# Paced issue of the later embedding gathers on the Pool queue

A Trainium2 kernel in raw Bass, reviewed for correctness before it was run.

## The reference

~~~python
import numpy as np
import jax
import jax.numpy as jnp
def _softmax(x, axis=-1):
    return jax.nn.softmax(x, axis=axis)
def _gelu(x):
    return jax.nn.gelu(x, approximate=True)
def _silu(x):
    return jax.nn.silu(x)
def _sigmoid(x):
    return jax.nn.sigmoid(x)
def _layernorm(x, axis=-1, eps=1e-05):
    m = jnp.mean(x, axis=axis, keepdims=True)
    v = jnp.var(x, axis=axis, keepdims=True)
    return (x - m) / jnp.sqrt(v + eps)
def _scatter_add(tgt, idx, src, axis=0):
    return tgt.at[idx].add(src)
def _segment_sum(src, seg, n):
    return jax.ops.segment_sum(src, seg, n)
kernel_name = 'mk_dlrm_tower_d1_rec_r8_26dd7d'
def setup_inputs(seed: int=0):
    np.random.seed(seed)
    _w = jnp.asarray
    def _rec_inputs():
        import jax
        import jax.numpy as jnp
        _tk = jax.random.key(seed)
        ids = jnp.stack([jax.random.randint(jax.random.fold_in(_tk, 200 + f), (512,), 0, v, jnp.int32) for f, v in enumerate([1250, 1250, 12500, 1000, 1000, 1250, 125000, 1250, 1000, 1250, 1000, 1000, 1250, 12500, 1000, 1250, 12500, 1000, 12500, 1000, 1000, 12500, 12500, 12500, 1000, 1000])], axis=1)
        tbl_0 = 0.05 * jax.random.normal(jax.random.fold_in(_tk, 500 + 0), (1250, 128), jnp.float32)
        tbl_1 = 0.05 * jax.random.normal(jax.random.fold_in(_tk, 500 + 1), (1250, 128), jnp.float32)
        tbl_2 = 0.05 * jax.random.normal(jax.random.fold_in(_tk, 500 + 2), (12500, 128), jnp.float32)
        tbl_3 = 0.05 * jax.random.normal(jax.random.fold_in(_tk, 500 + 3), (1000, 128), jnp.float32)
        tbl_4 = 0.05 * jax.random.normal(jax.random.fold_in(_tk, 500 + 4), (1000, 128), jnp.float32)
        tbl_5 = 0.05 * jax.random.normal(jax.random.fold_in(_tk, 500 + 5), (1250, 128), jnp.float32)
        tbl_6 = 0.05 * jax.random.normal(jax.random.fold_in(_tk, 500 + 6), (125000, 128), jnp.float32)
        tbl_7 = 0.05 * jax.random.normal(jax.random.fold_in(_tk, 500 + 7), (1250, 128), jnp.float32)
        tbl_8 = 0.05 * jax.random.normal(jax.random.fold_in(_tk, 500 + 8), (1000, 128), jnp.float32)
        tbl_9 = 0.05 * jax.random.normal(jax.random.fold_in(_tk, 500 + 9), (1250, 128), jnp.float32)
        tbl_10 = 0.05 * jax.random.normal(jax.random.fold_in(_tk, 500 + 10), (1000, 128), jnp.float32)
        tbl_11 = 0.05 * jax.random.normal(jax.random.fold_in(_tk, 500 + 11), (1000, 128), jnp.float32)
        tbl_12 = 0.05 * jax.random.normal(jax.random.fold_in(_tk, 500 + 12), (1250, 128), jnp.float32)
        tbl_13 = 0.05 * jax.random.normal(jax.random.fold_in(_tk, 500 + 13), (12500, 128), jnp.float32)
        tbl_14 = 0.05 * jax.random.normal(jax.random.fold_in(_tk, 500 + 14), (1000, 128), jnp.float32)
        tbl_15 = 0.05 * jax.random.normal(jax.random.fold_in(_tk, 500 + 15), (1250, 128), jnp.float32)
        tbl_16 = 0.05 * jax.random.normal(jax.random.fold_in(_tk, 500 + 16), (12500, 128), jnp.float32)
        tbl_17 = 0.05 * jax.random.normal(jax.random.fold_in(_tk, 500 + 17), (1000, 128), jnp.float32)
        tbl_18 = 0.05 * jax.random.normal(jax.random.fold_in(_tk, 500 + 18), (12500, 128), jnp.float32)
        tbl_19 = 0.05 * jax.random.normal(jax.random.fold_in(_tk, 500 + 19), (1000, 128), jnp.float32)
        tbl_20 = 0.05 * jax.random.normal(jax.random.fold_in(_tk, 500 + 20), (1000, 128), jnp.float32)
        tbl_21 = 0.05 * jax.random.normal(jax.random.fold_in(_tk, 500 + 21), (12500, 128), jnp.float32)
        tbl_22 = 0.05 * jax.random.normal(jax.random.fold_in(_tk, 500 + 22), (12500, 128), jnp.float32)
        tbl_23 = 0.05 * jax.random.normal(jax.random.fold_in(_tk, 500 + 23), (12500, 128), jnp.float32)
        tbl_24 = 0.05 * jax.random.normal(jax.random.fold_in(_tk, 500 + 24), (1000, 128), jnp.float32)
        tbl_25 = 0.05 * jax.random.normal(jax.random.fold_in(_tk, 500 + 25), (1000, 128), jnp.float32)
        _rk = jax.random.fold_in(_tk, 7)
        r_dense_features = -0.000520686 + 1.00062 * jax.random.normal(jax.random.fold_in(_rk, 101), (512, 128), jnp.float32)
        W_top1 = 0.0405887 * jax.random.normal(jax.random.fold_in(_tk, 801), (607, 512), jnp.float32)
        W_top2 = 0.0441942 * jax.random.normal(jax.random.fold_in(_tk, 802), (512, 256), jnp.float32)
        W_top3 = 0.0625 * jax.random.normal(jax.random.fold_in(_tk, 803), (256, 1), jnp.float32)
        b_top1 = jnp.zeros((512,), jnp.float32)
        b_top2 = jnp.zeros((256,), jnp.float32)
        return (r_dense_features, ids, tbl_0, tbl_1, tbl_2, tbl_3, tbl_4, tbl_5, tbl_6, tbl_7, tbl_8, tbl_9, tbl_10, tbl_11, tbl_12, tbl_13, tbl_14, tbl_15, tbl_16, tbl_17, tbl_18, tbl_19, tbl_20, tbl_21, tbl_22, tbl_23, tbl_24, tbl_25, W_top1, b_top1, W_top2, b_top2, W_top3)
    r_dense_features, ids, tbl_0, tbl_1, tbl_2, tbl_3, tbl_4, tbl_5, tbl_6, tbl_7, tbl_8, tbl_9, tbl_10, tbl_11, tbl_12, tbl_13, tbl_14, tbl_15, tbl_16, tbl_17, tbl_18, tbl_19, tbl_20, tbl_21, tbl_22, tbl_23, tbl_24, tbl_25, W_top1, b_top1, W_top2, b_top2, W_top3 = _rec_inputs()
    def _L0_rec_setup():
        import jax, jax.numpy as jnp
        import numpy as np
        F = 26
        N = F + 1
        _TRIU_I, _TRIU_J = np.triu_indices(N, k=1)
        key = jax.random.key(seed)
        k1, k2 = jax.random.split(key)
        B, D = (2048, 128)
        dense_features = jax.random.normal(k1, (B, D), dtype=jnp.float32)
        sparse_features = jax.random.normal(k2, (B, F, D), dtype=jnp.float32)
        return {'dense_features': dense_features, 'sparse_features': sparse_features}
    _L0_rec_all = _L0_rec_setup()
    _L0_rec_in = {k: v for k, v in _L0_rec_all.items() if k in ()}
    del _L0_rec_all
    return {'r_dense_features': r_dense_features, 'ids': ids, 'tbl_0': tbl_0, 'tbl_1': tbl_1, 'tbl_2': tbl_2, 'tbl_3': tbl_3, 'tbl_4': tbl_4, 'tbl_5': tbl_5, 'tbl_6': tbl_6, 'tbl_7': tbl_7, 'tbl_8': tbl_8, 'tbl_9': tbl_9, 'tbl_10': tbl_10, 'tbl_11': tbl_11, 'tbl_12': tbl_12, 'tbl_13': tbl_13, 'tbl_14': tbl_14, 'tbl_15': tbl_15, 'tbl_16': tbl_16, 'tbl_17': tbl_17, 'tbl_18': tbl_18, 'tbl_19': tbl_19, 'tbl_20': tbl_20, 'tbl_21': tbl_21, 'tbl_22': tbl_22, 'tbl_23': tbl_23, 'tbl_24': tbl_24, 'tbl_25': tbl_25, 'W_top1': W_top1, 'b_top1': b_top1, 'W_top2': W_top2, 'b_top2': b_top2, 'W_top3': W_top3}
def reference(r_dense_features, ids, tbl_0, tbl_1, tbl_2, tbl_3, tbl_4, tbl_5, tbl_6, tbl_7, tbl_8, tbl_9, tbl_10, tbl_11, tbl_12, tbl_13, tbl_14, tbl_15, tbl_16, tbl_17, tbl_18, tbl_19, tbl_20, tbl_21, tbl_22, tbl_23, tbl_24, tbl_25, W_top1, b_top1, W_top2, b_top2, W_top3):
    import jax
    import jax.numpy as jnp
    def _L0_rec_ref(dense_features, sparse_features):
        import jax, jax.numpy as jnp
        import numpy as np
        F = 26
        N = F + 1
        _TRIU_I, _TRIU_J = np.triu_indices(N, k=1)
        combined = jnp.concatenate([dense_features[:, None, :], sparse_features], axis=1)
        interactions = jnp.einsum('bnd,bmd->bnm', combined, combined)
        interactions_flat = interactions[:, _TRIU_I, _TRIU_J]
        return jnp.concatenate([dense_features, interactions_flat], axis=1)
    e = jnp.stack([tbl_0[ids[:, 0]], tbl_1[ids[:, 1]], tbl_2[ids[:, 2]], tbl_3[ids[:, 3]], tbl_4[ids[:, 4]], tbl_5[ids[:, 5]], tbl_6[ids[:, 6]], tbl_7[ids[:, 7]], tbl_8[ids[:, 8]], tbl_9[ids[:, 9]], tbl_10[ids[:, 10]], tbl_11[ids[:, 11]], tbl_12[ids[:, 12]], tbl_13[ids[:, 13]], tbl_14[ids[:, 14]], tbl_15[ids[:, 15]], tbl_16[ids[:, 16]], tbl_17[ids[:, 17]], tbl_18[ids[:, 18]], tbl_19[ids[:, 19]], tbl_20[ids[:, 20]], tbl_21[ids[:, 21]], tbl_22[ids[:, 22]], tbl_23[ids[:, 23]], tbl_24[ids[:, 24]], tbl_25[ids[:, 25]]], axis=1)
    z = _L0_rec_ref(r_dense_features, e)
    z = z.reshape(z.shape[0], -1)
    h = jnp.concatenate([z, r_dense_features], axis=1)
    h = jnp.maximum(h @ W_top1 + b_top1, 0.0)
    h = jnp.maximum(h @ W_top2 + b_top2, 0.0)
    y = h @ W_top3
    return y
_drawn_inputs = setup_inputs
def setup_inputs(seed=0):
    import zlib
    import numpy as np
    out = dict(_drawn_inputs(seed))
    spreads = {'b_top1': (0.0, 0.1), 'b_top2': (0.0, 0.1)}
    factors = {}
    for name, (base, spread) in spreads.items():
        noise = np.random.default_rng([zlib.crc32(name.encode()), seed]).standard_normal(out[name].shape)
        drawn = base * np.exp(spread * noise) if base else spread * noise
        out[name] = jnp.asarray(drawn.astype(out[name].dtype))
    for name, factor in factors.items():
        out[name] = (out[name] * factor).astype(out[name].dtype)
    return out
~~~

## The kernel before

This version passed the check below.

~~~python
from contextlib import ExitStack
import numpy as np
import concourse.bass as bass
from concourse import mybir
ALU = mybir.AluOpType
ACT = mybir.ActivationFunctionType
F32 = mybir.dt.float32
F32R = mybir.dt.float32r
BF16 = mybir.dt.bfloat16
I32 = mybir.dt.int32
I16 = mybir.dt.int16
P = 128
B = 512
D = 128
F = 26
N = F + 1
NPAD = 32
RUN = 4
TILES = B // P
BANK = 512
H1, H2 = 512, 256
M1, M2 = H1 // P, H2 // P
ONEHOT_TABLES = [4, 10, 11, 19, 20, 24, 25, 3, 8, 14, 0]
VP = 125
CHUNKS = [8] * 10 + [10]
CH = max(CHUNKS)
SIZES = sorted(set(CHUNKS))
FIRST_COLUMN = {c: sum(x + 1 for x in SIZES if x < c) for c in SIZES}
ROW_COLUMNS = sum(c + 1 for c in SIZES)
BEFORE_TABLE = [sum(c - 1 for c in CHUNKS[:h]) for h in range(len(CHUNKS))]
VP_A = VP // 16 * 16
NOH = len(ONEHOT_TABLES)
TABLE_RING = 4
WORK_RING = 2
ROWS_RING = 3
GATHERED = [f for f in range(F) if f not in ONEHOT_TABLES]
SOURCES = [f + 1 for f in GATHERED]
GROUPS = [(t, SOURCES[i:i + 4]) for t in range(TILES) for i in range(0, len(SOURCES), 4)]
GROUPS[-1:] = [(TILES - 1, GROUPS[-1][1][:-1]), (TILES - 1, GROUPS[-1][1][-1:])]
AFTER_LOOKUP = [[], [], [0], [], [1], [2], [], [3], [4], [], [5]]
IN_GRAM = [6, 7]
BEFORE_GRAM = [[], [10, 11]]
AT_END = [[8, 9], [12]]
LAST = [13, 14, 15, 16]
ORDER = sum(AFTER_LOOKUP, []) + IN_GRAM
for _t in range(TILES - 2):
    ORDER += BEFORE_GRAM[_t] + AT_END[_t]
ORDER += LAST
assert ORDER == list(range(len(GROUPS)))
GROUPS_UP_TO = [sum(t <= tile for t, _ in GROUPS) for tile in range(TILES)]
WARM_UP = 14
HIGH, LOW = PARTS = range(2)
TRI = 3
TRIANGLE = []
_at = 0
for _i in range(0, N, TRI):
    TRIANGLE.append((_i, N - 1 - _i, _at))
    _at += TRI * (N - 1 - _i)
ZC = -(-_at // P)
ZUSED = _at
FIRST_COPIES = sum(at < P for _, _, at in TRIANGLE)
FIRST_ROWS = FIRST_COPIES * TRI
BY_VECTOR = len(TRIANGLE) - 2
def runs(features):
    out = []
    for slot, n in enumerate(features):
        if out and out[-1][1] + out[-1][2] == n:
            out[-1][2] += 1
        else:
            out.append([slot, n, 1])
    return out
def packed_w1(w1):
    first_row = [D + sum(N - 1 - a for a in range(i)) for i in range(N)]
    packed = np.zeros((ZC * P, H1), w1.dtype)
    for i, length, at in TRIANGLE:
        for u in range(TRI):
            left = N - 1 - (i + u)
            packed[at + u * length:at + u * length + left] = w1[first_row[i + u]:first_row[i + u] + left]
    chunks = list(packed.reshape(ZC, P, H1)) + [w1[0:D], w1[w1.shape[0] - D:]]
    return np.ascontiguousarray(np.stack(chunks, axis=1))
def build(nc, dense_by_column, ids, ids_by_table, tables, w1, w2, columns, identity, table_rows, out):
    with ExitStack() as ctx:
        def sb(name, shape, dt):
            return ctx.enter_context(nc.sbuf_tensor(name, shape, dt))
        def sem(name):
            return ctx.enter_context(nc.semaphore(name))
        ident_sb = sb("ident_sb", [P, P], F32)
        row_id = sb("row_id", [P, ROW_COLUMNS], F32)
        distance = sb("distance", [VP, B], F32)
        ident = ident_sb[:, :]
        zeros = sb("zeros", [P, BANK], BF16)
        ids_sb = sb("ids_sb", [P, TILES, F], I32)
        dense_sb = sb("dense_sb", [D, B], F32)
        rows_sb = sb("rows_sb", [P, ROWS_RING, len(GATHERED), D], F32)
        xt = sb("xt", [P, B // RUN, N, RUN], F32)
        table_sb = sb("table_sb", [VP, TABLE_RING, CH * D], F32)
        parts_sb = [sb(f"part{i}_sb", [VP, WORK_RING, CH * D], F32R) for i in PARTS]
        idrow = sb("idrow", [P, TABLE_RING, B], I16)
        onehot = sb("onehot", [VP, WORK_RING, CH, B], F32R)
        zz = sb("zz", [P, N + 1, NPAD], F32)
        z = sb("z", [P, ZC * P], F32)
        zt = sb("zt", [P, 2, ZC, P], F32)
        h1 = sb("h1", [P, 2, M1, P], F32)
        h2 = sb("h2", [P, TILES, M2, P], F32)
        w1_sb = sb("w1_sb", [P, ZC + 2, H1], F32)
        w1d = sb("w1d", [P, H1], F32)
        w2_sb = sb("w2_sb", [P, M1, H2], F32)
        columns_sb = sb("columns_sb", [P, M1 + 2 * M2], F32)
        b1_sb = columns_sb[:, 0:M1]
        b2_sb = columns_sb[:, M1:M1 + M2]
        w3_sb = columns_sb[:, M1 + M2:M1 + 2 * M2]
        y_sb = sb("y_sb", [P, P], F32)
        def bank(name, banks=1):
            return ctx.enter_context(nc.psum_tensor(name, [P, banks, BANK], F32))
        ps_a = bank("ps_a", 2)
        ps_rows = bank("ps_rows", 2)
        ps_gram = bank("ps_gram", 2)
        ps_z = bank("ps_z")
        ps_h2 = bank("ps_h2")
        SPB = NPAD // 2
        ids_landed = sem("ids_landed")
        ident_landed = sem("ident_landed")
        row_id_landed = sem("row_id_landed")
        dense_landed = sem("dense_landed")
        w1_landed = sem("w1_landed")
        layers_landed = sem("layers_landed")
        idrow_landed = [sem(f"idrow_landed{i}") for i in range(TABLE_RING)]
        table_landed = [sem(f"table_landed{i}") for i in range(TABLE_RING)]
        group_landed = [sem(f"group_landed{g}") for g in range(len(GROUPS))]
        zeros_ready = sem("zeros_ready")
        gram_zeroed = sem("gram_zeroed")
        w1d_summed = sem("w1d_summed")
        onehot_ready = sem("onehot_ready")
        last_onehot_ready = sem("last_onehot_ready")
        dense_copied = sem("dense_copied")
        distance_ready = sem("distance_ready")
        part_ready = [sem(f"part{i}_ready") for i in PARTS]
        lookup_done = sem("lookup_done")
        lookup_copied = sem("lookup_copied")
        group_turned = sem("group_turned")
        group_copied = sem("group_copied")
        gram_done = sem("gram_done")
        blocks_turned = sem("blocks_turned")
        first_chunk_packed = sem("first_chunk_packed")
        triangle_packed = sem("triangle_packed")
        z_turned = sem("z_turned")
        z_copied = sem("z_copied")
        h1_done = sem("h1_done")
        h1_low_ready = sem("h1_low_ready")
        h1_high_ready = sem("h1_high_ready")
        h2_done = sem("h2_done")
        h2_ready = sem("h2_ready")
        y_done = sem("y_done")
        y_copied = sem("y_copied")
        stored = sem("stored")
        def diagonal(i, length):
            flat, step = zz[:, :, :].rearrange("p m n -> p (m n)"), NPAD + 1
            first = i * step + 1
            return flat[:, first:first + TRI * step].rearrange("p (r l) -> p r l", r=TRI)[:, :, 0:length]
        def z_bank(t, c):
            return ps_rows[:, 0, :] if t == TILES - 1 and c == 0 else ps_z[:, 0, :]
        def h2_block(t, m):
            return ps_rows[:, 1, 0:P] if t == TILES - 1 and m == M2 - 1 else ps_h2[:, 0, m * P:(m + 1) * P]
        def y_row(t):
            return ps_h2[NPAD * t:NPAD * t + 1, 0, H2:H2 + P]
        block = ctx.enter_context(nc.Block())
        @block.sync
        def _(sp):
            def load_table(h):
                s, f = h % TABLE_RING, ONEHOT_TABLES[h]
                if h >= TABLE_RING:
                    sp.wait_ge(lookup_done, h - TABLE_RING + 1)
                sp.dma_start(idrow[:, s, :], ids_by_table[h:h + 1, :].to_broadcast([P, B])).then_inc(idrow_landed[s], 16)
                n = CHUNKS[h] * D
                rows = tables[f].rearrange("(p c) d -> p (c d)", c=CHUNKS[h])
                sp.dma_start(table_sb[0:VP_A, s, 0:n], rows[0:VP_A, :]).then_inc(table_landed[s], 16)
                sp.dma_start(table_sb[VP_A:VP, s, 0:n], rows[VP_A:VP, :]).then_inc(table_landed[s], 16)
            sp.dma_start(ids_sb[:, :, :], ids).then_inc(ids_landed, 16)
            for h in range(NOH):
                load_table(h)
            sp.dma_start(w1_sb[:, :, :], w1).then_inc(w1_landed, 16)
            sp.dma_start(w2_sb[:, :, :], w2).then_inc(layers_landed, 16)
            sp.dma_start(columns_sb[:, :], columns).then_inc(layers_landed, 16)
            sp.wait_ge(y_copied, TILES)
            sp.dma_start(out.rearrange("(t p) o -> t (o p)", p=P), y_sb[0:P:NPAD, :]).then_inc(stored, 16)
            sp.wait_ge(stored, 16)
        @block.gpsimd
        def _(pool):
            pool.wait_ge(ids_landed, 16)
            for g, (t, features) in enumerate(GROUPS):
                if t >= ROWS_RING and t != GROUPS[g - 1][0]:
                    pool.wait_ge(group_turned, GROUPS_UP_TO[t - ROWS_RING])
                for n in features:
                    f = n - 1
                    pool.indirect_dma_start(
                        rows_sb[:, t % ROWS_RING, GATHERED.index(f), :], None, tables[f],
                        bass.IndirectOffsetOnAxis(ids_sb[:, t, f:f + 1], 0),
                    ).then_inc(group_landed[g], 16)
        @block.tensor
        def _(pe):
            def lookup(h):
                w, chunks = h % WORK_RING, CHUNKS[h]
                if h >= 2:
                    pe.wait_ge(lookup_copied, h - 1)
                for part in PARTS:
                    pe.wait_ge(part_ready[part], h + 1)
                    for c in range(chunks):
                        if part == HIGH and c < chunks - 1:
                            pe.wait_ge(onehot_ready, BEFORE_TABLE[h] + c + 1)
                        elif part == HIGH:
                            pe.wait_ge(last_onehot_ready, h + 1)
                        last = pe.matmul(ps_a[:, h % 2, :], parts_sb[part][:, w, c * D:(c + 1) * D],
                                         onehot[:, w, c, :], start=(part == HIGH and c == 0),
                                         stop=(part == LOW and c == chunks - 1))
                last.then_inc(lookup_done, 1)
            def turn_group(g):
                t, features = GROUPS[g]
                if g >= 2:
                    pe.wait_ge(group_copied, g - 1)
                if g == 0:
                    pe.wait_ge(ident_landed, 16)
                pe.wait_ge(group_landed[g], 16 * len(features))
                for slot, n in enumerate(features):
                    last = pe.transpose(ps_rows[:, g % 2, slot * P:(slot + 1) * P],
                                        rows_sb[:, t % ROWS_RING, GATHERED.index(n - 1), :], ident)
                last.then_inc(group_turned, 1)
            def gram(t, half):
                if half == 0:
                    pe.wait_ge(group_copied, GROUPS_UP_TO[t])
                    pe.wait_ge(lookup_copied, NOH)
                    if t == 0:
                        pe.wait_ge(dense_copied, 1)
                        pe.wait_ge(gram_zeroed, 1)
                    else:
                        pe.wait_ge(blocks_turned, t)
                for s in range(SPB):
                    for j in range(P // NPAD):
                        b = t * P + j * NPAD + half * SPB + s
                        x = xt[:, b // RUN, :, b % RUN]
                        last = pe.matmul(ps_gram[j * NPAD:j * NPAD + N, half, s * N:(s + 1) * N], x, x,
                                         start=True, stop=True)
                if half == 1:
                    last.then_inc(gram_done, 1)
            def turn_z(t, chunks):
                if t < TILES - 1:
                    pe.wait_ge(triangle_packed, t + 1)
                elif 0 in chunks:
                    pe.wait_ge(first_chunk_packed, 1)
                else:
                    pe.wait_ge(triangle_packed, t + 2)
                if t:
                    pe.wait_ge(z_copied, t)
                for c in chunks:
                    last = pe.transpose(z_bank(t, c)[:, c * P:(c + 1) * P], z[:, c * P:(c + 1) * P], ident)
                last.then_inc(z_turned, 1)
            def layer1_dense(t):
                if t == 0:
                    pe.wait_ge(w1d_summed, 1)
                    pe.wait_ge(lookup_copied, NOH)
                else:
                    pe.wait_ge(h1_low_ready, t)
                    pe.wait_ge(h1_high_ready, t)
                for m in range(M1):
                    pe.matmul(ps_a[:, m // 2, (m % 2) * P:(m % 2 + 1) * P], w1d[:, m * P:(m + 1) * P],
                              dense_sb[:, t * P:(t + 1) * P], start=(m % 2 == 0), stop=False, skip_group_check=True)
            def layer1_pairs(t, k, chunks=range(ZC)):
                if k == 0:
                    if t == 0:
                        pe.wait_ge(w1_landed, 16)
                    pe.wait_ge(z_copied, t + 1 + (t == TILES - 1 and ZC - 1 in chunks))
                for m in range(2 * k, 2 * k + 2):
                    for c in chunks:
                        last = pe.matmul(ps_a[:, k, (m % 2) * P:(m % 2 + 1) * P], w1_sb[:, c, m * P:(m + 1) * P],
                                         zt[:, t % 2, c, :], start=False, stop=(c == ZC - 1), skip_group_check=True)
                if ZC - 1 in chunks:
                    last.then_inc(h1_done, 1)
            def layer2(t, half):
                if half == 0:
                    pe.wait_ge(layers_landed, 32)
                    if t:
                        pe.wait_ge(h2_ready, M2 * t)
                pe.wait_ge(h1_high_ready if half else h1_low_ready, t + 1)
                for k in range(half * M1 // 2, (half + 1) * M1 // 2):
                    for m in range(M2):
                        last = pe.matmul(ps_h2[:, 0, m * P:(m + 1) * P], w2_sb[:, k, m * P:(m + 1) * P], h1[:, t % 2, k, :],
                                         start=(k == 0 and m == 0), stop=(k == M1 - 1), skip_group_check=True)
                if half:
                    last.then_inc(h2_done, 1)
            def layer2_last():
                t = TILES - 1
                pe.wait_ge(y_copied, t)
                for half, ready in enumerate((h1_low_ready, h1_high_ready)):
                    pe.wait_ge(ready, t + 1)
                    for m in range(M2):
                        for k in range(half * M1 // 2, (half + 1) * M1 // 2):
                            last = pe.matmul(h2_block(t, m), w2_sb[:, k, m * P:(m + 1) * P], h1[:, t % 2, k, :],
                                             start=(k == 0), stop=(k == M1 - 1))
                        if half:
                            last.then_inc(h2_done, 1)
            def layer3(tiles):
                for k in range(M2):
                    if tiles[-1] == TILES - 1:
                        pe.wait_ge(h2_ready, M2 * (TILES - 1) + k + 1)
                    elif k == 0:
                        pe.wait_ge(h2_ready, M2 * (tiles[-1] + 1))
                    for t in tiles:
                        last = pe.matmul(y_row(t), w3_sb[:, k:k + 1], h2[:, t, k, :],
                                         start=(k == 0), stop=(k == M2 - 1))
                last.then_inc(y_done, 1)
            pe.wait_ge(zeros_ready, 1)
            for _ in range(WARM_UP):
                pe.matmul(ps_z[:, 0, :], zeros[:, 0:P], zeros[:, :], start=True, stop=True)
            for h in range(NOH):
                lookup(h)
                for g in AFTER_LOOKUP[h]:
                    turn_group(g)
            for half in range(2):
                gram(0, half)
                turn_group(IN_GRAM[half])
            layer1_dense(0)
            turn_z(0, range(ZC))
            for k in range(2):
                layer1_pairs(0, k)
            for t in range(TILES - 2):
                for g in BEFORE_GRAM[t]:
                    turn_group(g)
                for half in range(2):
                    gram(t + 1, half)
                    layer2(t, half)
                for g in AT_END[t]:
                    turn_group(g)
                layer1_dense(t + 1)
                turn_z(t + 1, range(ZC))
                for k in range(2):
                    layer1_pairs(t + 1, k)
            t = TILES - 2
            for g in LAST[:-1]:
                turn_group(g)
            layer2(t, 0)
            turn_group(LAST[-1])
            layer2(t, 1)
            t = TILES - 1
            for half in range(2):
                gram(t, half)
            layer1_dense(t)
            turn_z(t, range(1))
            layer3(range(TILES - 1))
            layer1_pairs(t, 0, range(1))
            turn_z(t, range(1, ZC))
            layer1_pairs(t, 1, range(1))
            layer1_pairs(t, 0, range(1, ZC))
            layer1_pairs(t, 1, range(1, ZC))
            layer2_last()
            layer3([t])
        @block.vector
        def _(dve):
            dve.memset(zeros[:, :], 0.0).then_inc(zeros_ready, 1)
            dve.memset(ps_gram[:, :, 0:SPB * N], 0.0).then_inc(gram_zeroed, 1)
            dve.wait_ge(row_id_landed, 16)
            def prepare_lookup(h):
                s, w = h % TABLE_RING, h % WORK_RING
                dve.wait_ge(idrow_landed[s], 16 * (h // TABLE_RING + 1))
                if h >= WORK_RING:
                    dve.wait_ge(lookup_done, h - WORK_RING + 1)
                first, n = FIRST_COLUMN[CHUNKS[h]], CHUNKS[h] * D
                for c in range(CHUNKS[h] - 1):
                    dve.tensor_scalar(onehot[:, w, c, :], idrow[0:VP, s, :],
                                      row_id[0:VP, first + c:first + c + 1], None, ALU.is_equal).then_inc(onehot_ready, 1)
                dve.wait_ge(part_ready[HIGH], h + 1)
                dve.tensor_tensor(parts_sb[LOW][:, w, 0:n], table_sb[:, s, 0:n], parts_sb[HIGH][:, w, 0:n].bitcast(F32),
                                  ALU.subtract).then_inc(part_ready[LOW], 1)
            for h in range(NOH):
                prepare_lookup(h)
            dve.memset(z[:, ZUSED:], 0.0)
            dve.wait_ge(w1_landed, 16)
            dve.tensor_tensor(w1d[:, :], w1_sb[:, ZC, :], w1_sb[:, ZC + 1, :], ALU.add).then_inc(w1d_summed, 1)
            for t in range(TILES):
                dve.wait_ge(gram_done, t + 1)
                if t:
                    dve.wait_ge(triangle_packed, t)
                blocks = ps_gram[:, :, 0:SPB * N].rearrange("p k (s m) -> p m k s", m=N)
                if t < TILES - 1:
                    dve.transpose(zz[:, 0:N, :], blocks).then_inc(blocks_turned, 1)
                    dve.wait_ge(blocks_turned, t + 1)
                else:
                    dve.transpose(zz[:, 0:FIRST_ROWS, :], blocks[:, 0:FIRST_ROWS]).then_inc(blocks_turned, 1)
                    dve.transpose(zz[:, FIRST_ROWS:N, :], blocks[:, FIRST_ROWS:N]).then_inc(blocks_turned, 1)
                    dve.wait_ge(blocks_turned, t + 2)
                if t:
                    dve.wait_ge(z_turned, t)
                for i, length, at in TRIANGLE if t < TILES - 1 else TRIANGLE[FIRST_COPIES:BY_VECTOR]:
                    last = dve.tensor_copy(
                        z[:, at:at + TRI * length].rearrange("p (r l) -> p r l", r=TRI),
                        diagonal(i, length))
                last.then_inc(triangle_packed, 1)
                dve.wait_ge(h1_done, 2 * (t + 1))
                if t == 0:
                    dve.wait_ge(layers_landed, 32)
                if t >= 2:
                    dve.wait_ge(h2_done, t - 1)
                for m in range(M1 // 2, M1):
                    last = dve.tensor_scalar(h1[:, t % 2, m, :], ps_a[:, 1, (m % 2) * P:(m % 2 + 1) * P],
                                             b1_sb[:, m:m + 1], 0.0, ALU.add, ALU.max)
                last.then_inc(h1_high_ready, 1)
        @block.scalar
        def _(act):
            def round_table(h):
                s, w = h % TABLE_RING, h % WORK_RING
                act.wait_ge(table_landed[s], 32 * (h // TABLE_RING + 1))
                if h >= WORK_RING:
                    act.wait_ge(lookup_done, h - WORK_RING + 1)
                n = CHUNKS[h] * D
                act.copy(parts_sb[HIGH][:, w, 0:n], table_sb[:, s, 0:n]).then_inc(part_ready[HIGH], 1)
            def last_onehot(h):
                s, w = h % TABLE_RING, h % WORK_RING
                negated = FIRST_COLUMN[CHUNKS[h]] + CHUNKS[h]
                act.wait_ge(idrow_landed[s], 16 * (h // TABLE_RING + 1))
                if h:
                    act.wait_ge(last_onehot_ready, h)
                act.activation(distance[:, :], idrow[0:VP, s, :], ACT.Abs, bias=row_id[0:VP, negated:negated + 1]) \
                   .then_inc(distance_ready, 1)
                if h >= WORK_RING:
                    act.wait_ge(lookup_done, h - WORK_RING + 1)
                act.wait_ge(distance_ready, h + 1)
                act.activation(onehot[:, w, CHUNKS[h] - 1, :], distance[:, :], ACT.Relu, bias=1.0, scale=-1.0) \
                   .then_inc(last_onehot_ready, 1)
            def copy_lookup(h):
                act.wait_ge(lookup_done, h + 1)
                act.copy(xt[:, :, ONEHOT_TABLES[h] + 1, :],
                         ps_a[:, h % 2, :].rearrange("p (q r) -> p q r", r=RUN)).then_inc(lookup_copied, 1)
            def copy_group(g):
                t, features = GROUPS[g]
                act.wait_ge(group_turned, g + 1)
                for slot, n, count in runs(features):
                    last = act.copy(
                        xt[:, t * P // RUN:(t + 1) * P // RUN, n:n + count, :].rearrange("p q n r -> p n q r"),
                        ps_rows[:, g % 2, slot * P:(slot + count) * P].rearrange("p (n q r) -> p n q r", n=count, r=RUN))
                last.then_inc(group_copied, 1)
            def pack_triangle(copies, turned, packed):
                act.wait_ge(blocks_turned, turned)
                act.wait_ge(z_turned, TILES - 1)
                for i, length, at in copies:
                    last = act.copy(z[:, at:at + TRI * length].rearrange("p (r l) -> p r l", r=TRI),
                                    diagonal(i, length))
                last.then_inc(packed, 1)
            def copy_z(t, chunks=range(ZC)):
                first, count = chunks[0], len(chunks)
                act.wait_ge(z_turned, t + 1 + (first > 0))
                if t >= 2:
                    act.wait_ge(h1_done, 2 * (t - 1))
                act.copy(zt[:, t % 2, first:first + count, :],
                         z_bank(t, first)[:, first * P:(first + count) * P].rearrange("p (c b) -> p c b", c=count)) \
                   .then_inc(z_copied, 1)
            def relu1_low(t):
                act.wait_ge(h1_done, 2 * t + 1)
                if t == 0:
                    act.wait_ge(layers_landed, 32)
                if t >= 2:
                    act.wait_ge(h2_done, t - 1)
                for m in range(M1 // 2):
                    last = act.activation(h1[:, t % 2, m, :], ps_a[:, 0, m * P:(m + 1) * P], ACT.Relu, bias=b1_sb[:, m:m + 1])
                last.then_inc(h1_low_ready, 1)
            def relu2(t):
                for m in range(M2):
                    act.wait_ge(h2_done, t + 1 + (m if t == TILES - 1 else 0))
                    act.activation(h2[:, t, m, :], h2_block(t, m), ACT.Relu, bias=b2_sb[:, m:m + 1]) \
                       .then_inc(h2_ready, 1)
            def copy_y(t):
                act.wait_ge(y_done, 2 if t == TILES - 1 else 1)
                act.copy(y_sb[NPAD * t:NPAD * t + 1, :], y_row(t)).then_inc(y_copied, 1)
            act.dma_start(row_id[:, :], table_rows).then_inc(row_id_landed, 16)
            act.dma_start(dense_sb[:, :], dense_by_column).then_inc(dense_landed, 16)
            act.dma_start(ident_sb[:, :], identity).then_inc(ident_landed, 16)
            act.wait_ge(row_id_landed, 16)
            for h in range(WORK_RING):
                last_onehot(h)
                round_table(h)
            act.wait_ge(dense_landed, 16)
            act.copy(xt[:, :, 0, :], dense_sb[:, :].rearrange("p (q r) -> p q r", r=RUN)).then_inc(dense_copied, 1)
            for h in range(NOH):
                copy_lookup(h)
                if h + WORK_RING < NOH:
                    round_table(h + WORK_RING)
                    last_onehot(h + WORK_RING)
                for g in AFTER_LOOKUP[h]:
                    copy_group(g)
            for g in IN_GRAM:
                copy_group(g)
            copy_z(0)
            for t in range(TILES - 2):
                relu1_low(t)
                for g in BEFORE_GRAM[t]:
                    copy_group(g)
                relu2(t)
                for g in AT_END[t]:
                    copy_group(g)
                copy_z(t + 1)
            t = TILES - 2
            relu1_low(t)
            for g in LAST:
                copy_group(g)
            relu2(t)
            pack_triangle(TRIANGLE[:FIRST_COPIES], TILES, first_chunk_packed)
            copy_z(t + 1, range(1))
            pack_triangle(TRIANGLE[BY_VECTOR:], TILES + 1, triangle_packed)
            copy_z(t + 1, range(1, ZC))
            for t in range(TILES - 1):
                copy_y(t)
            t = TILES - 1
            relu1_low(t)
            relu2(t)
            copy_y(t)
_INPUTS = [f"tbl_{f}" for f in range(F)]
def kernel(**inputs):
    import concourse.bacc as bacc
    from concourse.bass_utils import run_bass_kernel_spmd
    nc = bacc.Bacc("TRN2", target_bir_lowering=False, num_devices=1)
    arrays = {name: np.ascontiguousarray(inputs[name]) for name in _INPUTS}
    arrays["dense_by_column"] = np.ascontiguousarray(np.asarray(inputs["r_dense_features"]).T)
    ids = np.asarray(inputs["ids"])
    arrays["ids_by_table"] = np.ascontiguousarray(ids.T[ONEHOT_TABLES].astype(np.int16))
    arrays["ids"] = np.ascontiguousarray(ids.reshape(TILES, P, F).transpose(1, 0, 2))
    arrays["w1"] = packed_w1(np.asarray(inputs["W_top1"]))
    arrays["w2"] = np.ascontiguousarray(np.asarray(inputs["W_top2"]).reshape(M1, P, H2).transpose(1, 0, 2))
    b1, b2, w3 = (np.asarray(inputs[name]) for name in ("b_top1", "b_top2", "W_top3"))
    arrays["columns"] = np.ascontiguousarray(
        np.concatenate([b1.reshape(M1, P).T, b2.reshape(M2, P).T, w3.reshape(M2, P).T], axis=1))
    arrays["identity"] = np.eye(P, dtype=np.float32)
    columns = []
    for c in SIZES:
        rows = np.arange(P * c, dtype=np.float32).reshape(P, c)
        columns += [rows, -rows[:, c - 1:]]
    arrays["table_rows"] = np.ascontiguousarray(np.concatenate(columns, axis=1))
    a = {name: nc.dram_tensor(name, x.shape, mybir.dt.from_np(x.dtype), kind="ExternalInput").ap()
         for name, x in arrays.items()}
    out = nc.dram_tensor("y", (B, 1), F32, kind="ExternalOutput").ap()
    build(nc, a["dense_by_column"], a["ids"], a["ids_by_table"], [a[f"tbl_{f}"] for f in range(F)],
          a["w1"], a["w2"], a["columns"], a["identity"], a["table_rows"], out)
    result = run_bass_kernel_spmd(nc, [arrays], core_ids=[0])
    return result.results[0]["y"]
~~~

## The change

The Pool engine issues 60 indirect gathers (15 tables for each of 4 batch tiles), and nothing holds back those of the first three tiles, so they can crowd the DMA engines while the one-hot table loads and the weights are also on their way. From group 7 on, the change puts a small memset of a scratch tensor behind each gather and makes each memset wait for the one before it. This spreads the later gathers over time. The scratch tensor is never read, so the arithmetic and all existing hand-offs between engines stay as they were.

~~~diff
--- before.py
+++ after.py
@@ -48,8 +48,9 @@
 ORDER += LAST
 assert ORDER == list(range(len(GROUPS)))
 GROUPS_UP_TO = [sum(t <= tile for t, _ in GROUPS) for tile in range(TILES)]
 WARM_UP = 14
+PACED_FROM = 7
 HIGH, LOW = PARTS = range(2)
 TRI = 3
 TRIANGLE = []
 _at = 0
@@ -96,8 +97,9 @@
         table_sb = sb("table_sb", [VP, TABLE_RING, CH * D], F32)
         parts_sb = [sb(f"part{i}_sb", [VP, WORK_RING, CH * D], F32R) for i in PARTS]
         idrow = sb("idrow", [P, TABLE_RING, B], I16)
         onehot = sb("onehot", [VP, WORK_RING, CH, B], F32R)
+        unread = sb("unread", [P, 256], F32)
         zz = sb("zz", [P, N + 1, NPAD], F32)
         z = sb("z", [P, ZC * P], F32)
         zt = sb("zt", [P, 2, ZC, P], F32)
         h1 = sb("h1", [P, 2, M1, P], F32)
@@ -126,8 +128,9 @@
         layers_landed = sem("layers_landed")
         idrow_landed = [sem(f"idrow_landed{i}") for i in range(TABLE_RING)]
         table_landed = [sem(f"table_landed{i}") for i in range(TABLE_RING)]
         group_landed = [sem(f"group_landed{g}") for g in range(len(GROUPS))]
+        unread_written = sem("unread_written")
         zeros_ready = sem("zeros_ready")
         gram_zeroed = sem("gram_zeroed")
         w1d_summed = sem("w1d_summed")
         onehot_ready = sem("onehot_ready")
@@ -185,8 +188,9 @@
             sp.dma_start(out.rearrange("(t p) o -> t (o p)", p=P), y_sb[0:P:NPAD, :]).then_inc(stored, 16)
             sp.wait_ge(stored, 16)
         @block.gpsimd
         def _(pool):
+            paced = 0
             pool.wait_ge(ids_landed, 16)
             for g, (t, features) in enumerate(GROUPS):
                 if t >= ROWS_RING and t != GROUPS[g - 1][0]:
                     pool.wait_ge(group_turned, GROUPS_UP_TO[t - ROWS_RING])
@@ -195,8 +199,13 @@
                     pool.indirect_dma_start(
                         rows_sb[:, t % ROWS_RING, GATHERED.index(f), :], None, tables[f],
                         bass.IndirectOffsetOnAxis(ids_sb[:, t, f:f + 1], 0),
                     ).then_inc(group_landed[g], 16)
+                    if g >= PACED_FROM:
+                        if paced:
+                            pool.wait_ge(unread_written, paced)
+                        paced += 1
+                        pool.memset(unread[:, :], 0.0).then_inc(unread_written, 1)
         @block.tensor
         def _(pe):
             def lookup(h):
                 w, chunks = h % WORK_RING, CHUNKS[h]
~~~

## The check

The check is the build for the chip, then a run in the instruction-level simulator with its race detector on. The run must end, and the outputs must be finite and agree with the reference within bounds. The ways it can end:

A. it passes
B. a data race: two accesses to the same memory (SBUF, PSUM or DRAM) that nothing orders, a PSUM bank conflict among them
C. a semaphore race: a wait that different increments can meet, or an increment or clear that is not ordered with a wait and can change what the wait sees
D. deadlock or hang: instructions wait on each other for ever, whether the build finds the cycle, the simulator stops, or the run times out
E. NaN or inf turns up in an output or on the way
F. wrong values: finite, but they differ from the reference by more than the check allows
G. a read of memory that was never written or still holds another tile's data, or an access out of bounds
H. the build refuses the kernel: no space, an operand or instruction that the hardware rules do not allow, or a check of the builder such as low-precision accumulation
I. the chip stops the program with an error

## The review, before the run

The diff adds one SBUF tensor, one semaphore, one Python counter, and a wait and a memset inside the Pool gather loop. No other engine's stream changes.

**SBUF space.** This is the place that deserves the least trust. Bytes per partition before the change:
- `xt` 55296, `onehot` 40960, `rows_sb` 3·15·512 = 23040.
- `table_sb` 20480, the two `parts_sb` 20480, `w1_sb` 10240.
- `idrow`, `h1`, `h2` and `w2_sb` 4096 each, `zz` 3584, `zt` 3072.
- `distance`, `dense_sb` and `w1d` 2048 each, `z` 1536, `zeros` 1024.
- `ident_sb` 512, `y_sb` 512, `ids_sb` 416, `row_id` 80, `columns_sb` 32.

The sum is 203792. `unread` adds 256·4 = 1024, giving 204816. The Trainium skill's SBUF page puts usable space on trn2 at about 208 KiB, or 212992 bytes, after the descriptor scratch. About 8 KiB remains, and rounding the few odd sizes does not consume that. Tensors allocated after `unread` move by 1024 bytes, which keeps their alignment.

**Write after write on `unread`.** All memsets write the same bytes from one engine. Pool program order alone should not be trusted here. The code has `if paced: pool.wait_ge(unread_written, paced)` before every memset but the first, and `paced` is the number of memsets already issued. Memset k+1 therefore waits until k have completed, and the writes form a chain. Nothing reads `unread`, so there is no read to order or to find uninitialised.

**Semaphore counts.** `len(SOURCES)` is 15, so tiles 0 to 2 have groups of 4, 4, 4, 3 and tile 3 has 4, 4, 4, 2, 1, which makes 17 groups. Groups 7 to 16 contain 3 + 15 + 15 = 33 gathers, hence 33 memsets and a final value of 33. The waits run from 1 to 32, each for the whole number of earlier increments. Only Pool increments this semaphore and only Pool waits on it, so no other increment can satisfy a wait early. The last memset has no waiter and needs none.

**Semaphore supply.** There were 58 semaphores, 17 of them for groups. The new one makes 59, under the 256 on the core, of which some are reserved.

**Deadlock.** A memset depends only on the previous memset, so each new wait clears without help from another engine. The only older Pool wait in the loop is at g = 12: `pool.wait_ge(group_turned, GROUPS_UP_TO[t - ROWS_RING])`, which needs 4. Groups 0 to 3 are not paced, and PE turns them through `AFTER_LOOKUP`, before any gram. Group 7 is paced, but its gathers precede that wait, so `IN_GRAM` still gets its rows. No cycle appears.

**Reuse of `rows_sb`.** Tile 3 overwrites ring slot 0 only after `group_turned` reaches 4, which covers all four groups of tile 0. This is unchanged, and the pacing only delays the writes.

**Gather completion.** Each group keeps its own `group_landed[g]`, and PE waits for `16 * len(features)`. The memset increments a different semaphore by 1, so DMA and compute increments are not mixed.

**Changed timing.** Later gathers land later. Every consumer of them goes through `group_landed`, `group_turned` and `group_copied`, so delay alone cannot expose stale rows. PSUM hand-offs are untouched.

**Legality.** The memset is fp32, in SBUF, on 128 partitions starting at 0. It touches no PSUM, so Pool may run it. It may contend with VectorE for the shared port, which costs time but not correctness. `paced` is local to the Pool function and set before the loop.

**Numerics.** No operand, accumulation flag or rounding step changes, so the outputs should match the earlier version.

Chances: A 94%, B 1%, C 1%, D 1%, E 0.3%, F 0.5%, G 0.4%, H 1.5%, I 0.3%.

Forecast: A

## The result

The version passed the check. It also gave the right result on a Trainium2 chip.

## An earlier try

An earlier version of this change failed with a data race:

~~~text
RaceCondition: Single-core race (core 0)
WRITE(unread) without proper synchronization with prior op WRITE(unread) which is Pool instruction #33, but this WRITE is only synchronized with Pool instructions through #4.
Prior Instruction I-186 :  PL Memset out=[dt.float32@unread_set:[[256, 128], [1, 256]]] mode=Const constant=0 
Current Instruction I-190 :  PL Memset out=[dt.float32@unread_set:[[256, 128], [1, 256]]] mode=Const constant=0 
~~~

From that version to this one:

~~~diff
--- before.py
+++ after.py
@@ -129,6 +129,7 @@
         idrow_landed = [sem(f"idrow_landed{i}") for i in range(TABLE_RING)]
         table_landed = [sem(f"table_landed{i}") for i in range(TABLE_RING)]
         group_landed = [sem(f"group_landed{g}") for g in range(len(GROUPS))]
+        unread_written = sem("unread_written")
         zeros_ready = sem("zeros_ready")
         gram_zeroed = sem("gram_zeroed")
         w1d_summed = sem("w1d_summed")
@@ -188,6 +189,7 @@
             sp.wait_ge(stored, 16)
         @block.gpsimd
         def _(pool):
+            paced = 0
             pool.wait_ge(ids_landed, 16)
             for g, (t, features) in enumerate(GROUPS):
                 if t >= ROWS_RING and t != GROUPS[g - 1][0]:
@@ -199,7 +201,10 @@
                         bass.IndirectOffsetOnAxis(ids_sb[:, t, f:f + 1], 0),
                     ).then_inc(group_landed[g], 16)
                     if g >= PACED_FROM:
-                        pool.memset(unread[:, :], 0.0)
+                        if paced:
+                            pool.wait_ge(unread_written, paced)
+                        paced += 1
+                        pool.memset(unread[:, :], 0.0).then_inc(unread_written, 1)
         @block.tensor
         def _(pe):
             def lookup(h):
~~~

## Which parts matter

Each of these was run through the same check:

- the change without its part at lines 199 to 199 (from `@block.tensor`) of the kernel before: passed the check

## Why

The change adds one new hazard, and it lies on `unread`. 33 memsets on Pool write the same 128 × 256 fp32 region. The earlier try decides this point. With a bare `pool.memset(unread[:, :], 0.0)` the check stopped on "WRITE(unread) without proper synchronization with prior op WRITE(unread)", and both instructions named are Pool memsets. Program order on Pool did not count as order, even for writes of identical zeros that nothing reads.

The passing version chains the writes. Each memset carries `.then_inc(unread_written, 1)`. Every memset but the first stands behind `pool.wait_ge(unread_written, paced)`, where `paced` is the number of memsets placed before it.

Groups 7 to 16 hold 3 + 15 + 15 = 33 gathers, so the waits run 1 to 32 and the semaphore ends at 33. Each wait equals the whole number of earlier increments. A lower value can be met only by a prefix of the chain, so no wait can pass early.

Three small slips would break this; none was run.
- Moving `paced += 1` above the guard and wait would make the first memset wait for 1. Only that memset supplies the 1, and it stands behind the wait on the same engine, so Pool would stop there.
- Waiting for `paced - 1` would leave each memset unordered against the one just before it, which is the kind of pair the race message names.
- Hanging the increment on `group_landed[g]` would mix an increment of 1 into a count that PE reads as `16 * len(features)`.

The waits add no cycle between engines. In Pool order a wait on `unread_written` stands after its producer, and no memset has a wait of its own beyond the one for the memset before it. The only older wait in the loop fires at g = 12 and asks `group_turned` for 4. Groups 0 to 3 were gathered earlier on Pool without pacing. PE turns them in `AFTER_LOOKUP`, before any gram. Group 7 is paced, but its gathers stand before the g = 12 wait, so `IN_GRAM` still receives its rows.

Later arrival of rows is harmless. PE reads a group only after `pe.wait_ge(group_landed[g], 16 * len(features))`, and tile 3 reuses slot 0 of `rows_sb` only after the `group_turned` wait. Neither line changed.

The new tensor fits. The per-partition total rises from 203792 to 204816 bytes, under the roughly 208 KiB the Trainium skill's SBUF page gives as usable. The run with the in-loop part left out also passed. It kept the allocation and the semaphore, so neither harms the build or the outputs by itself. It also shows that the pacing is not needed for a right result.

The evidence does not settle whether the pacing helps the speed, since no timing is printed. It also does not show whether the unordered memsets of the earlier try would have done any harm beyond the race report.

## On a chip

This version also gave the right result on a Trainium2 chip, so its correctness is not left open for the run reported. Whether the unchained memsets would misbehave on a chip is not shown: the Trainium skill's GPSIMD Engine Reference says consecutive Pool instructions are no barrier between the Q7 cores, but its hazard is a read of partitions that another core wrote, and `unread` is never read. The effect of the pacing on time rests on nothing shown.

## The review in hindsight

The forecast was right. The step that decided it was "Pool program order alone should not be trusted here", followed by matching `if paced: pool.wait_ge(unread_written, paced)` to the number of memsets already issued. That is exactly the ordering the earlier try lacked when it failed.

The counts of 33 memsets, waits 1 to 32 and one added semaphore hold up against `GROUPS` and `PACED_FROM`.

One real flaw is the ranking. SBUF space was called "the place that deserves the least trust", although the review's own sum left about 8 KiB free. The run without the in-loop part confirms that the allocation was harmless. The write chain on `unread` was the place where a small omission did fail the check, and it should have come first.

## What to carry to other kernels

When dummy instructions are added only to shape timing, give their scratch output the same care as real data: repeated memsets of one buffer on Pool need a semaphore chain or an explicit drain between them, even if the bytes are equal and nobody reads them. Check that each wait value equals the number of increments already placed ahead of it, with the first instruction unguarded. Keep such a chain on its own semaphore, apart from the DMA completion counts.
